# A change to a kernel

A Trainium2 kernel in raw Bass. Each change is traced through the code before it is run; then its result is given, and at the end why.

## The inputs

From the reference program:

~~~python
kernel_name = 'mk_macaron_d1_jaxref_r8_38d75e'
_drawn_inputs = setup_inputs
def setup_inputs(seed: int=0):
    np.random.seed(seed)
    _w = jnp.asarray
    def _L0_attn_setup():
        import jax, jax.numpy as jnp
        import numpy as np
        D_MODEL = 128
        Q_HEADS = 16
        KV_HEADS = 4
        HEAD_DIM = D_MODEL // Q_HEADS
        KV_DIM = HEAD_DIM * KV_HEADS
        GROUPS = Q_HEADS // KV_HEADS
        LN_EPS = 1e-05
        NEG_INF = -10000000000.0
        key = jax.random.key(seed)
        ks = jax.random.split(key, 6)
        b, n = (2, 256)
        def xavier(k, fan_in, fan_out):
            limit = np.sqrt(6.0 / (fan_in + fan_out)).astype(np.float32)
            return jax.random.uniform(k, (fan_in, fan_out), jnp.float32, -limit, limit)
        return {'x': jax.random.normal(ks[0], (b, n, D_MODEL), jnp.float32), 'Wq': xavier(ks[1], D_MODEL, D_MODEL), 'bq': jnp.zeros((D_MODEL,), jnp.float32), 'Wk': xavier(ks[2], D_MODEL, KV_DIM), 'bk': jnp.zeros((KV_DIM,), jnp.float32), 'Wv': xavier(ks[3], D_MODEL, KV_DIM), 'bv': jnp.zeros((KV_DIM,), jnp.float32), 'ln_g': jnp.ones((D_MODEL,), jnp.float32), 'ln_b': jnp.zeros((D_MODEL,), jnp.float32), 'Wo': xavier(ks[4], D_MODEL, D_MODEL), 'bo': jnp.zeros((D_MODEL,), jnp.float32)}
    _L0_attn_in = _L0_attn_setup()
    def _L0_ffn_setup():
        import jax, jax.numpy as jnp
        import numpy as np
        DIM = 128
        HIDDEN = 384
        SCALE = 1.0 / 127.0
        def _dequant(w_int, dtype):
            return w_int.astype(dtype) * jnp.asarray(SCALE, dtype)
        key = jax.random.key(seed)
        k_x, k_g, k_u, k_d = jax.random.split(key, 4)
        x = jax.random.normal(k_x, (4, 256, DIM), dtype=jnp.float32)
        w_gate = jax.random.randint(k_g, (HIDDEN, DIM), -127, 128, dtype=jnp.int32)
        w_up = jax.random.randint(k_u, (HIDDEN, DIM), -127, 128, dtype=jnp.int32)
        w_down = jax.random.randint(k_d, (DIM, HIDDEN), -127, 128, dtype=jnp.int32)
        return {'x': x, 'w_gate': w_gate, 'w_up': w_up, 'w_down': w_down}
    _L0_ffn_in = _L0_ffn_setup()
    _d = {'L0_attn_x': _L0_attn_in['x'], 'L0_attn_Wq': _L0_attn_in['Wq'], 'L0_attn_bq': _L0_attn_in['bq'], 'L0_attn_Wk': _L0_attn_in['Wk'], 'L0_attn_bk': _L0_attn_in['bk'], 'L0_attn_Wv': _L0_attn_in['Wv'], 'L0_attn_bv': _L0_attn_in['bv'], 'L0_attn_ln_g': _L0_attn_in['ln_g'], 'L0_attn_ln_b': _L0_attn_in['ln_b'], 'L0_attn_Wo': _L0_attn_in['Wo'], 'L0_attn_bo': _L0_attn_in['bo'], 'L0_ffn_w_gate': _L0_ffn_in['w_gate'], 'L0_ffn_w_up': _L0_ffn_in['w_up'], 'L0_ffn_w_down': _L0_ffn_in['w_down']}
    _x0 = _d['L0_attn_x']
    _d['L0_attn_x'] = jax.random.normal(jax.random.fold_in(jax.random.key(seed), 1), (8, 512, 128), dtype=_x0.dtype)
    del _x0
    return _d
def setup_inputs(seed=0):
    import zlib
    import numpy as np
    out = dict(_drawn_inputs(seed))
    spreads = {'L0_attn_bq': (0.0, 0.8),
     'L0_attn_bk': (0.0, 0.8),
     'L0_attn_bv': (0.0, 0.8),
     'L0_attn_ln_g': (1.0, 0.6),
     'L0_attn_ln_b': (0.0, 0.8),
     'L0_attn_bo': (0.0, 0.8)}
    factors = {'L0_attn_Wq': 8.0, 'L0_attn_Wk': 8.0, 'L0_attn_Wv': 8.0, 'L0_attn_Wo': 7.215}
    for name, (base, spread) in spreads.items():
        noise = np.random.default_rng([zlib.crc32(name.encode()), seed]).standard_normal(out[name].shape)
        drawn = base * np.exp(spread * noise) if base else spread * noise
        out[name] = jnp.asarray(drawn.astype(out[name].dtype))
    for name, factor in factors.items():
        out[name] = (out[name] * factor).astype(out[name].dtype)
    return out
~~~

## The kernel

This version passes the check below.

~~~python
from contextlib import ExitStack
import numpy as np
import concourse.bass as bass
from concourse import mybir
F32 = mybir.dt.float32
F16 = mybir.dt.float16
BF16 = mybir.dt.bfloat16
I32 = mybir.dt.int32
ALU = mybir.AluOpType
ACT = mybir.ActivationFunctionType
AX = mybir.AxisListType
P = 128
ENTRIES, TOKENS, D = 8, 512, 128
TILES = TOKENS // P
G, H, HD = 4, 4, 8
KB = 32
BLOCKS = TOKENS // KB
CHUNKS = 3
HIDDEN = CHUNKS * P
EPS = 1e-5
WSCALE = 2.0 ** -7
QSCALE = float(HD) ** -0.5
TANH_SCALE = 0.5 * 128.0 / 127.0
FFN_SCALE = 0.25 * (128.0 / 127.0) ** 3
MASKED = -1e30
PROBS_RING = 8
ADDED = 9
PACK = {}
_at = 0
for _name, _n in (("wqkv", G * P + 2 * P), ("wo", D), ("ln_b", P), ("bo", D),
                  ("bq", G), ("bk", 1), ("bv", 1), ("ln_g", 1), ("ident", P), ("mask_s", P), ("mask_t", P),
                  ("eye", KB), ("block", H * HD), ("low_q", 1), ("low_k", 1), ("neg_half", TILES), ("eps", TILES), ("minus_one", TILES), ("zero", 1)):
    PACK[_name] = (_at, _at + _n)
    _at += _n
PACKED = _at
SCORE_TILES = [(t, tuple(range(h, h + n))) for t in range(BLOCKS)
               for n in ((4 if t < 4 else 2 if t < 8 else 1),) for h in range(0, H, n)]
FIRST_HALF = sum(t < BLOCKS // 2 for t, _ in SCORE_TILES)
def spread(stage, pieces, start, end, cost=None):
    cost = cost or [1] * len(pieces)
    total, at, placed = sum(cost), 0, []
    for piece, c in zip(pieces, cost):
        placed.append((start + (end - start) * at / total, (stage,) + piece))
        at += c
    return placed
def timeline():
    placed = spread("S", [("keys", 0)] + [("queries", g) for g in range(G)] + [("values", 0)], *AT_PROJECTIONS)
    scores = spread("S", [("scores", s) for s in range(len(SCORE_TILES))], *AT_SCORES,
                    [KB * (t + 1) * len(heads) + 130 for t, heads in SCORE_TILES])
    placed += scores
    placed += [(scores[FIRST_HALF][0] - 1e-6, ("S", "maxima", 0)), (AT_SCORES[1], ("S", "maxima", 1))]
    probs = spread("P", [("probs", u) for u in range(BLOCKS)], *AT_PROBS,
                   [TOKENS - KB * u + 60 for u in range(BLOCKS)])
    placed += probs
    places = [at for at, _ in probs] + [AT_PROBS[1]] * 2
    placed += [(places[u + 1] + 1e-6, ("P", "mix", u)) for u in range(BLOCKS)]
    placed += [(at, ("B",) + piece) for at, piece in AT_BACK]
    placed += [(at, ("F",) + piece) for at, piece in AT_FRONT]
    return [item for _, item in sorted(placed, key=lambda x: x[0])]
AT_PROJECTIONS = (0.0, 0.07)
AT_SCORES = (0.11, 0.97)
AT_PROBS = (0.03, 0.95)
AT_BACK = [(0.04, ("sums", 0)), (0.10, ("turn_out", 0)), (0.14, ("stats", "inner")), (0.21, ("norm", "inner")),
           (0.24, ("turn", "inner")), (0.30, ("out_proj", 0)), (0.34, ("stats", "ln3")), (0.41, ("norm", "ln3")),
           (0.45, ("turn", "ln3")), (0.52, ("hidden", 0)), (0.55, ("gated", 0)), (0.59, ("parts", 0)),
           (0.60, ("hidden", 1)), (0.63, ("gated", 1)), (0.67, ("parts", 1)),
           (0.68, ("hidden", 2)), (0.71, ("gated", 2)), (0.75, ("parts", 2)), (0.85, ("down", 0))]
AT_FRONT = [(0.01, ("stats", "ln1")), (0.08, ("norm", "ln1")), (0.12, ("turn", "ln1")),
            (0.17, ("hidden", 0)), (0.20, ("gated", 0)), (0.25, ("parts", 0)),
            (0.26, ("hidden", 1)), (0.29, ("gated", 1)), (0.35, ("parts", 1)),
            (0.36, ("hidden", 2)), (0.39, ("gated", 2)), (0.44, ("parts", 2)), (0.55, ("down", 0)), (0.60, ("carry", 0)),
            (0.61, ("stats", "ln2")), (0.70, ("norm", "ln2")), (0.80, ("turn", "ln2"))]
def work_uses(item):
    stage, what, k = item
    n = {"keys": 1, "queries": 1, "values": 1, "scores": 1, "sums": 1, "turn_out": 2, "turn": 1,
         "hidden": 2, "down": 1, "out_proj": 1}.get(what, 0)
    return [(stage, what, k, j) for j in range(n)]
SCORE_BANKS, OTHER_BANKS = 2, 2
WORK = SCORE_BANKS + OTHER_BANKS
ST_BANKS = 3
STAGES = "FSPB"
NORM_ON_SCALAR = ("ln1", "ln2", "inner", "ln3")
TIMELINE = timeline()
USES = [u for item in TIMELINE for u in work_uses(item)]
SLOT = {u: i % SCORE_BANKS for i, u in enumerate(u for u in USES if u[1] == "scores")}
SLOT.update({u: SCORE_BANKS + i % OTHER_BANKS for i, u in enumerate(u for u in USES if u[1] != "scores")})
PER = {s: {stage: sum(1 for u in USES if SLOT[u] == s and u[0] == stage) for stage in STAGES}
       for s in range(WORK)}
UNITS = [(u, g, n) for u in range(BLOCKS) for n in (1 if TOKENS - KB * u > 256 else 2 if TOKENS - KB * u >= 128 else 4,)
         for g in range(0, G, n)]
assert len(UNITS) % ST_BANKS == 0
UNITS_UPTO = [sum(1 for v, _, _ in UNITS if v <= u) for u in range(BLOCKS)]
class Step:
    LEAD = {"F": 2, "S": 1, "P": 0, "B": -1}
    def __init__(self, b, parity):
        self.b, self.parity = b, parity
        self.before = {stage: b + lead for stage, lead in self.LEAD.items()}
        self.stages = STAGES
        if isinstance(b, int):
            self.stages = [stage for stage in STAGES if 0 <= self.before[stage] < ENTRIES]
            self.before = {stage: min(max(n, 0), ENTRIES) for stage, n in self.before.items()}
    def items(self):
        return [i for i in TIMELINE if i[0] in self.stages]
    def upto(self, stage, per, k):
        return self.before[stage] * per + k
    def work(self, use):
        s = SLOT[use]
        rank = sum(1 for u in USES[:USES.index(use) + 1] if SLOT[u] == s and u[0] in self.stages)
        return self.work_before(s) + rank
    def work_before(self, slot):
        if isinstance(self.b, int):
            return sum(n * PER[slot][stage] for stage, n in self.before.items())
        return self.b * sum(PER[slot].values()) + sum(PER[slot][stage] * lead for stage, lead in self.LEAD.items())
def wait_for(eng, sem, value):
    if not isinstance(value, int) or value > 0:
        eng.wait_ge(sem, value)
def macaron(nc, x, packed, wgu, wd, out):
    x_v = x.rearrange("e (i p) d -> e p i d", p=P)
    out_v = out.rearrange("e (i p) d -> e p i d", p=P)
    with ExitStack() as ctx:
        def sb(name, shape, dt=F32):
            return ctx.enter_context(nc.sbuf_tensor(name, [P] + shape, dt))
        def sem(name):
            return ctx.enter_context(nc.semaphore(name))
        params = sb("params", [PACKED])
        def par(name):
            a, z = PACK[name]
            return params[:, a:z]
        wgu_i = sb("wgu_i", [2 * HIDDEN], I32)
        wd_i = sb("wd_i", [HIDDEN], I32)
        wgu_s = sb("wgu_s", [2 * HIDDEN], F16)
        wd_s = sb("wd_s", [HIDDEN], F16)
        NQKV = G * P + 2 * P
        w_hi = sb("w_hi", [NQKV], F16)
        w_lo = sb("w_lo", [NQKV], F16)
        wo_g = sb("wo_g", [D])
        wo_hi = sb("wo_hi", [D], F16)
        wo_lo = sb("wo_lo", [D], F16)
        bo_all = sb("bo_all", [D])
        bq_s = sb("bq_s", [G])
        mask_s = sb("mask_s_b", [P], BF16)
        mask_t = sb("mask_t_b", [P], BF16)
        eye = sb("eye_b", [KB], BF16)
        ident = par("ident")
        WK, WV = G * P, G * P + P
        x_in = sb("x_in", [TILES, D])
        x_front = sb("x_front", [TILES, D])
        x_mid = sb("x_mid", [ENTRIES, TILES, D])
        x_att = sb("x_att", [TILES, D])
        y = sb("y", [TILES, D])
        ln = {}
        for name in ("ln1", "ln2", "inner", "ln3"):
            ln[name] = dict(
                bn=sb(f"{name}_bn", [TILES, 6]), mv=sb(f"{name}_mv", [TILES, 2]), rstd=sb(f"{name}_rstd", [TILES]),
                var=sb(f"{name}_var", [TILES]), s_var=sem(f"{name}_var_eps"),
                minus=sb(f"{name}_minus_rstd", [TILES]), s_minus=sem(f"{name}_minus_rstd_ready"),
                shift=sb(f"{name}_shift", [TILES]), s_shift=sem(f"{name}_shift_ready"),
                xn=sb(f"{name}_xn", [TILES, D]), hi=sb(f"{name}_hi", [TOKENS], F16), lo=sb(f"{name}_lo", [TOKENS], F16),
                s_bn=sem(f"{name}_tile_stats"), s_mv=sem(f"{name}_moments"), s_rstd=sem(f"{name}_rstd_ready"),
                s_xn=sem(f"{name}_normalised"), s_hi=sem(f"{name}_high_part"))
        gate = sb("gate", [1])
        attended = sb("attended", [TILES, D])
        ln["ln1"]["src"], ln["ln2"]["src"], ln["inner"]["src"], ln["ln3"]["src"] = x_in, x_front, attended, x_att
        ffn = {}
        for st in "FB":
            ffn[st] = dict(
                th=sb(f"{st}_th", [2, TOKENS]), a=sb(f"{st}_a", [2, TOKENS]), h=sb(f"{st}_h", [CHUNKS, TOKENS]),
                hi=sb(f"{st}_hhi", [CHUNKS, TOKENS], F16), lo=sb(f"{st}_hlo", [CHUNKS, TOKENS], F16),
                s_th=sem(f"{st}_tanh_ready"), s_hi=sem(f"{st}_hidden_high"), s_lo=sem(f"{st}_hidden_low"))
        q_hi = sb("q_hi", [2, TOKENS], F16)
        q_f = sb("q_f", [2, TOKENS])
        q_rows = sb("q_rows", [2, BLOCKS, G, KB], F16)
        k_rows = sb("k_rows", [TOKENS], F16)
        k_diag = sb("k_diag", [2, BLOCKS, H, KB], F16)
        v_turned = sb("v_turned", [TOKENS])
        v_diag = sb("v_diag", [2, BLOCKS, H * HD])
        m_all = sb("m_all", [2, H, 8])
        m_parts = sb("m_parts", [2, 2, KB], F16)
        m_turned = sb("m_turned", [2, 2, KB], F16)
        probs = sb("probs", [PROBS_RING, G, TOKENS])
        prob_sum = sb("prob_sum", [G, TOKENS])
        num_t = sb("num_t", [TOKENS])
        den_t = sb("den_t", [TOKENS])
        rden = sb("rden", [TILES * G * H])
        work = ctx.enter_context(nc.psum_tensor("work", [P, WORK, 512], F32))
        mix = ctx.enter_context(nc.psum_tensor("mix", [P, 512], F32))
        st_ps = ctx.enter_context(nc.psum_tensor("st_ps", [P, ST_BANKS, 512], F32))
        def bank(use):
            return work[:, SLOT[use], :]
        params_loaded, ints_loaded, x_loaded, y_free = sem("params_loaded"), sem("ints_loaded"), sem("x_loaded"), sem("y_free")
        weights_ready, wo_scaled, w_high, bias_product = sem("weights_ready"), sem("wo_scaled"), sem("w_high"), sem("bias_product")
        k_cleared = sem("k_diag_cleared")
        filled = [sem(f"work{s}_filled") for s in range(WORK)]
        drained = [sem(f"work{s}_drained") for s in range(WORK)]
        q_high, q_done, k_done, k_placed = sem("q_high"), sem("q_rows_ready"), sem("k_rows_ready"), sem("k_diag_ready")
        v_done = sem("v_diag_ready")
        m_high, m_split, m_turn, m_in_rows = sem("m_high"), sem("m_split"), sem("m_turned_ready"), sem("m_in_q_rows")
        st_filled, exp_done, mix_done, sum_done = sem("st_filled"), sem("exp_done"), sem("mix_done"), sem("prob_sum_done")
        num_out = sem("num_out")
        x_mid_done = sem("x_mid_done")
        SETUP = 9
        block = ctx.enter_context(nc.Block())
        def run(eng, piece):
            for b in range(-2, 1):
                step(eng, piece, Step(b, b % 2))
            with eng.Fori(1, 4, 2) as b:
                step(eng, piece, Step(b, 1))
                step(eng, piece, Step(b + 1, 0))
            for b in range(5, ENTRIES + 1):
                step(eng, piece, Step(b, b % 2))
        def st_tile(st, e, n, w):
            return st_ps[:, e % ST_BANKS, 0:n * w].rearrange("p (j w) -> p j w", w=w)
        def step(eng, piece, st):
            for item in st.items():
                piece(st, *item)
        def wait_drained(eng, st, use):
            eng.wait_ge(drained[SLOT[use]], st.work(use))
        def wait_filled(eng, st, use):
            eng.wait_ge(filled[SLOT[use]], st.work(use))
        @block.sync
        def _(sp):
            sp.dma_start(x_in[:, :, :], x_v[0]).then_inc(x_loaded, 16)
            sp.dma_start(params[:, :], packed).then_inc(params_loaded, 16)
            sp.dma_start(wgu_i[:, :], wgu).then_inc(ints_loaded, 16)
            sp.dma_start(wd_i[:, :], wd).then_inc(ints_loaded, 16)
            def piece(st, stage, what, k):
                if (stage, what) == ("F", "down") and (not isinstance(st.b, int) or st.b + 3 < ENTRIES):
                    wait_drained(sp, st, (stage, what, k, 0))
                    sp.dma_start(x_in[:, :, :], x_v[bass.ds(st.b + 3, 1)].rearrange("a p i d -> p (a i) d")
                                 ).then_inc(x_loaded, 16)
                if what == "maxima":
                    sp.wait_ge(m_turn, st.upto("S", 2, k + 1))
                    for g in range(G):
                        for part in range(2):
                            row = 3 * HD + part
                            sp.dma_start(
                                q_rows[row:row + 3 * KB + 1:KB, 1 - st.parity, 8 * k:8 * k + 8, g, :],
                                m_turned[KB * g:KB * g + KB, k, part, :]).then_inc(m_in_rows, 16)
                if (stage, what) == ("B", "down"):
                    wait_drained(sp, st, (stage, what, k, 0))
                    sp.dma_start(out_v[bass.ds(st.b - 1, 1)].rearrange("a p i d -> p (a i) d"), y[:, :, :]
                                 ).then_inc(y_free, 16)
            run(sp, piece)
            sp.wait_ge(y_free, 16 + 16 * ENTRIES)
        @block.tensor
        def _(pe):
            mm = nc.tensor.matmul
            pe.wait_ge(params_loaded, 16)
            mm(mix[:, 0:D], par("ln_b"), par("wo"), start=True, stop=True).then_inc(bias_product, 1)
            pe.wait_ge(weights_ready, SETUP)
            pe.wait_ge(k_cleared, 1)
            def begin(st, use):
                wait_for(pe, drained[SLOT[use]], st.work(use) - 1)
                return bank(use)
            def turn_tiles(st, use, src):
                ps = begin(st, use)
                for i in range(TILES):
                    last = nc.tensor.transpose(ps[:, P * i:P * i + P], src[:, P * i:P * i + P], ident)
                last.then_inc(filled[SLOT[use]], 1)
            def three_passes(ps, w_a, w_b, x_a, x_b, start):
                mm(ps, w_a, x_a, start=start, stop=False, skip_group_check=True)
                mm(ps, w_a, x_b, start=False, stop=False, skip_group_check=True)
                return mm(ps, w_b, x_a, start=False, stop=True, skip_group_check=True)
            def piece(st, stage, what, k):
                uses = work_uses((stage, what, k))
                if what in ("keys", "queries", "values"):
                    x2 = ln["ln2"]
                    a = {"keys": WK, "queries": P * k, "values": WV}[what]
                    if what == "keys":
                        s = SLOT[("F", "turn", "ln2", 0)]
                        pe.wait_ge(drained[s], st.work_before(s))
                    ps = begin(st, uses[0])
                    three_passes(ps, w_hi[:, a:a + P], w_lo[:, a:a + P], x2["hi"][:, :], x2["lo"][:, :], True
                                 ).then_inc(filled[SLOT[uses[0]]], 1)
                elif what == "scores":
                    t, heads = SCORE_TILES[k]
                    n = KB * (t + 1)
                    if k == 0:
                        pe.wait_ge(q_done, st.upto("S", G, G))
                        pe.wait_ge(k_placed, st.upto("S", 1, 1))
                    ps = begin(st, uses[0])
                    for j, h in enumerate(heads):
                        mm(ps[:, n * j:n * j + n], q_rows[:, 1 - st.parity, t, :, :], k_diag[:, 1 - st.parity, 0:t + 1, h, :],
                           start=(j == 0), stop=False, skip_group_check=True)
                    diag = ps[:, 0:n * len(heads)].rearrange("p (j n) -> p j n", n=n)[:, :, n - KB:n]
                    mm(diag, mask_s[:, :], eye[:, :].unsqueeze(1).to_broadcast([P, len(heads), KB]),
                       start=False, stop=True, skip_group_check=True).then_inc(filled[SLOT[uses[0]]], 1)
                elif what == "probs":
                    if k == 0:
                        pe.wait_ge(m_in_rows, st.upto("P", 2 * 2 * G * 16, 2 * 2 * G * 16))
                    w = TOKENS - KB * k
                    for e, (u, g, n) in enumerate(UNITS):
                        if u != k:
                            continue
                        wait_for(pe, exp_done, st.upto("P", len(UNITS), e + 1 - ST_BANKS))
                        o = st_tile(st, e, n, w)
                        for j in range(n):
                            mm(o[:, j, :], k_diag[:, st.parity, u, :, :], q_rows[:, st.parity, u:BLOCKS, g + j, :],
                               start=(j == 0), stop=False, skip_group_check=True)
                        mm(o[:, :, 0:KB], mask_t[:, :], eye[:, :].unsqueeze(1).to_broadcast([P, n, KB]),
                           start=False, stop=True, skip_group_check=True).then_inc(st_filled, 1)
                elif what == "mix":
                    w = TOKENS - KB * k
                    pe.wait_ge(exp_done, st.upto("P", len(UNITS), UNITS_UPTO[k]))
                    if k == 0:
                        pe.wait_ge(v_done, st.upto("P", 1, 1))
                        wait_for(pe, num_out, st.upto("P", 1, 0))
                    for g in range(G):
                        last = mm(mix[KB * g:KB * g + KB, KB * k:TOKENS], v_diag[:, st.parity, k, :], probs[:, k % PROBS_RING, g, 0:w],
                                  start=(k == 0), stop=(k == BLOCKS - 1), skip_group_check=True)
                    last.then_inc(mix_done, 1)
                elif what == "sums":
                    pe.wait_ge(sum_done, st.upto("B", ADDED, ADDED))
                    ps = begin(st, uses[0])
                    for g in range(G):
                        mm(ps[KB * g:KB * g + KB, :], par("block"), prob_sum[:, g, :], start=True, stop=False,
                           skip_group_check=True)
                    for u in range(ADDED, BLOCKS):
                        for g in range(G):
                            last = mm(ps[KB * g:KB * g + KB, KB * u:TOKENS], par("block"),
                                      probs[:, u % PROBS_RING, g, 0:TOKENS - KB * u], start=False, stop=(u == BLOCKS - 1),
                                      skip_group_check=True)
                    last.then_inc(filled[SLOT[uses[0]]], 1)
                elif what == "turn_out":
                    pe.wait_ge(num_out, st.upto("B", 1, 1))
                    turn_tiles(st, uses[0], num_t)
                    wait_drained(pe, st, ("B", "sums", 0, 0))
                    turn_tiles(st, uses[1], den_t)
                elif what == "turn":
                    L = ln[k]
                    pe.wait_ge(L["s_xn"], st.upto(stage, 1, 1))
                    turn_tiles(st, uses[0], L["xn"][:, :, :].rearrange("p i d -> p (i d)"))
                elif what == "hidden":
                    L, F = ln["ln1" if stage == "F" else "ln3"], ffn[stage]
                    if k == 0:
                        wait_low(st, "ln1" if stage == "F" else "ln3")
                    for j in range(2):
                        ps = begin(st, uses[j])
                        w = wgu_s[:, HIDDEN * j + P * k:HIDDEN * j + P * k + P]
                        mm(ps, w, L["hi"][:, :], start=True, stop=False)
                        mm(ps, w, L["lo"][:, :], start=False, stop=True).then_inc(filled[SLOT[uses[j]]], 1)
                elif what == "down":
                    F = ffn[stage]
                    pe.wait_ge(F["s_lo"], st.upto(stage, CHUNKS, CHUNKS))
                    ps = begin(st, uses[0])
                    for i in range(TILES):
                        for c in range(CHUNKS):
                            for part in ("hi", "lo"):
                                first, stop = (i == 0 and c == 0 and part == "hi"), (c == CHUNKS - 1 and part == "lo")
                                last = mm(ps[:, P * i:P * i + P], F[part][:, c, P * i:P * i + P], wd_s[:, P * c:P * c + P],
                                          start=first, stop=stop, skip_group_check=True)
                    last.then_inc(filled[SLOT[uses[0]]], 1)
                elif what == "out_proj":
                    L = ln["inner"]
                    wait_low(st, "inner")
                    ps = begin(st, uses[0])
                    for i in range(TILES):
                        o, t = ps[:, P * i:P * i + P], slice(P * i, P * i + P)
                        mm(o, L["hi"][:, t], wo_hi[:, :], start=(i == 0), stop=False, skip_group_check=True)
                        mm(o, L["hi"][:, t], wo_lo[:, :], start=False, stop=False, skip_group_check=True)
                        last = mm(o, L["lo"][:, t], wo_hi[:, :], start=False, stop=True, skip_group_check=True)
                    last.then_inc(filled[SLOT[uses[0]]], 1)
            def wait_low(st, name):
                wait_drained(pe, st, ("F" if name == "ln1" else "B", "turn", name, 0))
            run(pe, piece)
        @block.scalar
        def _(act):
            activate = nc.scalar.activation
            act.wait_ge(weights_ready, SETUP)
            def piece(st, stage, what, k):
                uses = work_uses((stage, what, k))
                if what in ("keys", "queries"):
                    if what == "keys":
                        i, scale, bias = 0, 1.0, par("bk")
                        wait_for(act, q_done, st.upto("S", G, 0))
                    else:
                        i, scale, bias = (k + 1) % 2, QSCALE, bq_s[:, k:k + 1]
                        if k == 1:
                            act.wait_ge(k_done, st.upto("S", 1, 1))
                        elif k > 1:
                            act.wait_ge(q_done, st.upto("S", G, k - 1))
                    wait_filled(act, st, uses[0])
                    activate(q_hi[:, i, :], bank(uses[0]), ACT.Identity, bias=bias, scale=scale).then_inc(q_high, 1)
                    activate(q_f[:, i, :], bank(uses[0]), ACT.Identity, bias=bias, scale=scale
                             ).then_inc(drained[SLOT[uses[0]]], 1)
                elif what == "values":
                    wait_filled(act, st, uses[0])
                    activate(v_turned[:, :], bank(uses[0]), ACT.Identity, bias=par("bv")).then_inc(drained[SLOT[uses[0]]], 1)
                elif what == "probs":
                    w = TOKENS - KB * k
                    wait_for(act, mix_done, st.upto("P", BLOCKS, k + 1 - PROBS_RING))
                    if k >= PROBS_RING:
                        act.wait_ge(sum_done, st.upto("P", ADDED, min(max(k + 1 - PROBS_RING, 2), ADDED)))
                    elif k == 0:
                        wait_for(act, sum_done, st.upto("P", ADDED, 0))
                    for e, (u, g, n) in enumerate(UNITS):
                        if u != k:
                            continue
                        act.wait_ge(st_filled, st.upto("P", len(UNITS), e + 1))
                        activate(probs[:, k % PROBS_RING, g:g + n, 0:w], st_tile(st, e, n, w), ACT.Exp
                                 ).then_inc(exp_done, 1)
                elif what == "norm" and k in NORM_ON_SCALAR:
                    L = ln[k]
                    act.wait_ge(L["s_shift"], st.upto(stage, 1, 1))
                    for i in range(TILES):
                        last = activate(L["xn"][:, i, :], L["src"][:, i, :], ACT.Identity, bias=L["shift"][:, i:i + 1],
                                        scale=L["rstd"][:, i:i + 1])
                    last.then_inc(L["s_xn"], 1)
                elif what == "sums":
                    act.wait_ge(mix_done, st.upto("B", BLOCKS, BLOCKS))
                    nc.scalar.copy(num_t[:, :], mix[:, :]).then_inc(num_out, 1)
                    wait_filled(act, st, uses[0])
                    nc.scalar.copy(den_t[:, :], bank(uses[0])).then_inc(drained[SLOT[uses[0]]], 1)
                elif what == "turn":
                    wait_filled(act, st, uses[0])
                    nc.scalar.copy(ln[k]["hi"][:, :], bank(uses[0])).then_inc(ln[k]["s_hi"], 1)
                elif what == "hidden":
                    F = ffn[stage]
                    wait_filled(act, st, uses[0])
                    activate(F["th"][:, k % 2, :], bank(uses[0]), ACT.Tanh, scale=TANH_SCALE).then_inc(F["s_th"], 1)
                elif what == "parts":
                    F = ffn[stage]
                    wait_drained(act, st, (stage, "hidden", k, 1))
                    nc.scalar.copy(F["hi"][:, k, :], F["h"][:, k, :]).then_inc(F["s_hi"], 1)
            run(act, piece)
        @block.vector
        def _(dve):
            v = nc.vector
            dve.wait_ge(params_loaded, 16)
            v.tensor_copy(w_hi[:, :], par("wqkv")).then_inc(w_high, 1)
            v.tensor_scalar(wo_g[:, :], par("wo"), par("ln_g"), None, ALU.mult).then_inc(wo_scaled, 1)
            v.tensor_copy(mask_s[:, :], par("mask_s")).then_inc(weights_ready, 1)
            v.tensor_copy(mask_t[:, :], par("mask_t")).then_inc(weights_ready, 1)
            v.tensor_copy(eye[:, :], par("eye")).then_inc(weights_ready, 1)
            v.tensor_scalar(bq_s[:, :], par("bq"), QSCALE, None, ALU.mult).then_inc(weights_ready, 1)
            dve.wait_ge(w_high, 1)
            v.tensor_tensor(w_lo[:, :], par("wqkv"), w_hi[:, :], ALU.subtract).then_inc(weights_ready, 1)
            dve.wait_ge(wo_scaled, 1)
            v.tensor_copy(wo_hi[:, :], wo_g[:, :]).then_inc(w_high, 1)
            dve.wait_ge(w_high, 2)
            v.tensor_tensor(wo_lo[:, :], wo_g[:, :], wo_hi[:, :], ALU.subtract).then_inc(weights_ready, 1)
            dve.wait_ge(bias_product, 1)
            v.tensor_tensor(bo_all[:, :], mix[:, 0:D], par("bo"), ALU.add).then_inc(weights_ready, 1)
            dve.wait_ge(ints_loaded, 32)
            v.tensor_scalar(wgu_s[:, :], wgu_i[:, :], WSCALE, None, ALU.mult).then_inc(weights_ready, 1)
            v.tensor_scalar(wd_s[:, :], wd_i[:, :], WSCALE, None, ALU.mult).then_inc(weights_ready, 1)
            dve.wait_ge(weights_ready, SETUP)
            dve.wait_ge(k_cleared, 1)
            def piece(st, stage, what, k):
                uses = work_uses((stage, what, k))
                if what in ("keys", "queries"):
                    wait_drained(dve, st, uses[0])
                    i = 0 if what == "keys" else (k + 1) % 2
                    o, low, s = ((k_rows[:, :].rearrange("p (u c) -> p u c", c=KB), par("low_k"), k_done)
                                 if what == "keys" else (q_rows[:, 1 - st.parity, :, k, :], par("low_q"), q_done))
                    v.scalar_tensor_tensor(out=o, in0=q_hi[:, i, :].rearrange("p (u c) -> p u c", c=KB), scalar=low,
                                           in1=q_f[:, i, :].rearrange("p (u c) -> p u c", c=KB),
                                           op0=ALU.mult, op1=ALU.add).then_inc(s, 1)
                if what == "keys":
                    dve.wait_ge(k_done, st.upto("S", 1, 1))
                    for h in range(H):
                        r = slice(KB * h, KB * h + KB)
                        last = v.tensor_copy(k_diag[r, 1 - st.parity, :, h, :], k_rows[r, :].rearrange("p (u c) -> p u c", c=KB))
                    last.then_inc(k_placed, 1)
                elif what == "values":
                    wait_drained(dve, st, uses[0])
                    v.transpose(v_diag[:, 1 - st.parity, :, :].rearrange("p u c -> p (u c)"), v_turned[:, :]).then_inc(v_done, 1)
                elif what == "scores":
                    t, heads = SCORE_TILES[k]
                    n, nh = KB * (t + 1), len(heads)
                    wait_filled(dve, st, uses[0])
                    v.tensor_reduce(m_all[:, t // 8, heads[0]:heads[0] + nh, t % 8],
                                    bank(uses[0])[:, 0:n * nh].rearrange("p (j n) -> p j n", n=n), AX.X, ALU.max
                                    ).then_inc(drained[SLOT[uses[0]]], 1)
                elif what == "maxima":
                    last_tile = (FIRST_HALF if k == 0 else len(SCORE_TILES)) - 1
                    wait_drained(dve, st, ("S", "scores", last_tile, 0))
                    m = m_all[:, k, :, :].rearrange("p h t -> p (h t)")
                    v.tensor_copy(m_parts[:, k, 0, :], m).then_inc(m_high, 1)
                    dve.wait_ge(m_high, st.upto("S", 2, k + 1))
                    v.tensor_tensor(m_parts[:, k, 1, :], m, m_parts[:, k, 0, :], ALU.subtract).then_inc(m_split, 1)
                    dve.wait_ge(m_split, st.upto("S", 2, k + 1))
                    wait_for(dve, m_in_rows, st.upto("S", 4 * G * 16, 0))
                    v.transpose(m_turned[:, k, :, :].rearrange("p a c -> p (a c)"),
                                m_parts[:, k, :, :].rearrange("p a c -> p (a c)")).then_inc(m_turn, 1)
                elif what == "carry":
                    dve.wait_ge(drained[SLOT[("F", "down", 0, 0)]], st.work(("F", "down", 0, 0)))
                    v.tensor_tensor(entry(x_mid, st.b + 2), x_front[:, :, :],
                                    bo_all[:, :].unsqueeze(1).to_broadcast([P, TILES, D]), ALU.add).then_inc(x_mid_done, 1)
                elif what == "turn_out":
                    wait_filled(dve, st, uses[1])
                    v.reciprocal(rden[:, :], bank(uses[1]).rearrange("p (c d) -> p c d", d=HD)[:, :, 0]
                                 ).then_inc(drained[SLOT[uses[1]]], 1)
                    wait_drained(dve, st, uses[1])
                    v.tensor_tensor(attended[:, :, :].rearrange("p i (c d) -> p (i c) d", d=HD),
                                    bank(uses[0]).rearrange("p (c d) -> p c d", d=HD),
                                    rden[:, :].unsqueeze(2).to_broadcast([P, TILES * G * H, HD]), ALU.mult
                                    ).then_inc(drained[SLOT[uses[0]]], 1)
                elif what == "stats":
                    L = ln[k]
                    if k == "ln1":
                        dve.wait_ge(x_loaded, st.upto("F", 16, 16))
                    else:
                        wait_drained(dve, st, {"ln2": ("F", "down", 0, 0), "inner": ("B", "turn_out", 0, 0),
                                               "ln3": ("B", "out_proj", 0, 0)}[k])
                    for i in range(TILES):
                        v.bn_stats(L["bn"][:, i, :], L["src"][:, i, :]).then_inc(L["s_bn"], 1)
                    dve.wait_ge(L["s_bn"], st.upto(stage, TILES, TILES))
                    v.memset(gate[:, :], 0.0)
                    for i in range(TILES):
                        v.bn_aggr(L["mv"][:, i, :], L["bn"][:, i, :]).then_inc(L["s_mv"], 1)
                elif what == "norm" and k not in NORM_ON_SCALAR:
                    L = ln[k]
                    dve.wait_ge(L["s_rstd"], st.upto(stage, 1, 1))
                    for i in range(TILES):
                        last = v.tensor_scalar(L["xn"][:, i, :], L["src"][:, i, :], L["mv"][:, i, 0:1], L["rstd"][:, i:i + 1],
                                               ALU.subtract, ALU.mult)
                    last.then_inc(L["s_xn"], 1)
                elif what == "turn":
                    L = ln[k]
                    dve.wait_ge(L["s_hi"], st.upto(stage, 1, 1))
                    v.tensor_tensor(L["lo"][:, :], bank(uses[0]), L["hi"][:, :], ALU.subtract
                                    ).then_inc(drained[SLOT[uses[0]]], 1)
                elif what == "gated":
                    uses = work_uses((stage, "hidden", k))
                    F = ffn[stage]
                    dve.wait_ge(F["s_th"], st.upto(stage, CHUNKS, k + 1))
                    v.scalar_tensor_tensor(out=F["a"][:, k % 2, :], in0=F["th"][:, k % 2, :], scalar=1.0, in1=bank(uses[0]),
                                           op0=ALU.add, op1=ALU.mult).then_inc(drained[SLOT[uses[0]]], 1)
                    wait_filled(dve, st, uses[1])
                    wait_drained(dve, st, uses[0])
                    v.tensor_tensor(F["h"][:, k, :], F["a"][:, k % 2, :], bank(uses[1]), ALU.mult
                                    ).then_inc(drained[SLOT[uses[1]]], 1)
                elif what == "down":
                    wait_filled(dve, st, uses[0])
                    if stage == "B":
                        dve.wait_ge(y_free, 16 + st.upto("B", 16, 0))
                    else:
                        wait_for(dve, x_mid_done, st.upto("F", 1, 0))
                    o, res = (x_front, x_in) if stage == "F" else (y, x_att)
                    v.scalar_tensor_tensor(out=flat(o), in0=bank(uses[0]), scalar=FFN_SCALE, in1=flat(res),
                                           op0=ALU.mult, op1=ALU.add).then_inc(drained[SLOT[uses[0]]], 1)
                elif what == "out_proj":
                    wait_filled(dve, st, uses[0])
                    dve.wait_ge(x_mid_done, st.upto("B", 1, 1))
                    v.tensor_tensor(x_att[:, :, :], bank(uses[0]).rearrange("p (i d) -> p i d", d=D), entry(x_mid, st.b - 1),
                                    ALU.add).then_inc(drained[SLOT[uses[0]]], 1)
            def entry(t, e):
                return t[:, e] if isinstance(e, int) else t[:, bass.ds(e, 1)].rearrange("p e i d -> p (e i) d")
            def flat(t):
                return t[:, :, :].rearrange("p i d -> p (i d)")
            run(dve, piece)
        @block.gpsimd
        def _(pool):
            g_ = nc.gpsimd
            g_.memset(k_diag[:, :, :, :, :], 0.0).then_inc(k_cleared, 1)
            g_.memset(y[:, 0, 0:1], 0.0).then_inc(y_free, 16)
            pool.wait_ge(weights_ready, SETUP)
            def piece(st, stage, what, k):
                uses = work_uses((stage, what, k))
                if what == "mix" and k < ADDED:
                    w = TOKENS - KB * k
                    pool.wait_ge(exp_done, st.upto("P", len(UNITS), UNITS_UPTO[k]))
                    e = probs[:, k % PROBS_RING, :, 0:w]
                    if k == 0:
                        if "B" in st.stages:
                            wait_filled(pool, st, ("B", "sums", 0, 0))
                        g_.tensor_tensor(prob_sum[:, :, 0:KB], e[:, :, 0:KB],
                                         par("zero").unsqueeze(2).to_broadcast([P, G, KB]), ALU.add).then_inc(sum_done, 1)
                    elif k == 1:
                        g_.tensor_tensor(prob_sum[:, :, KB:TOKENS], probs[:, 0, :, KB:TOKENS], e, ALU.add).then_inc(sum_done, 1)
                    else:
                        pool.wait_ge(sum_done, st.upto("P", ADDED, k))
                        o = prob_sum[:, :, KB * k:TOKENS]
                        g_.tensor_tensor(o, o, e, ALU.add).then_inc(sum_done, 1)
                elif what == "stats":
                    L = ln[k]
                    pool.wait_ge(L["s_mv"], st.upto(stage, TILES, TILES))
                    g_.tensor_tensor(L["var"][:, :], L["mv"][:, :, 1], par("eps"), ALU.add).then_inc(L["s_var"], 1)
                    pool.wait_ge(L["s_var"], st.upto(stage, 1, 1))
                    g_.tensor_tensor(L["rstd"][:, :], L["var"][:, :], par("neg_half"), ALU.pow).then_inc(L["s_rstd"], 1)
                    if k in NORM_ON_SCALAR:
                        pool.wait_ge(L["s_rstd"], st.upto(stage, 1, 1))
                        g_.tensor_tensor(L["minus"][:, :], L["rstd"][:, :], par("minus_one"), ALU.mult).then_inc(L["s_minus"], 1)
                        pool.wait_ge(L["s_minus"], st.upto(stage, 1, 1))
                        g_.tensor_tensor(L["shift"][:, :], L["mv"][:, :, 0], L["minus"][:, :], ALU.mult).then_inc(L["s_shift"], 1)
                elif what == "parts":
                    F = ffn[stage]
                    pool.wait_ge(F["s_hi"], st.upto(stage, CHUNKS, k + 1))
                    g_.tensor_tensor(F["lo"][:, k, :], F["h"][:, k, :], F["hi"][:, k, :], ALU.subtract).then_inc(F["s_lo"], 1)
            run(pool, piece)
    return nc
def layout(inputs):
    f = {n[len("L0_attn_"):]: np.asarray(a) for n, a in inputs.items() if n.startswith("L0_attn_")}
    one = np.float32
    def rows(w, keep):
        o = np.zeros(w.shape[:-2] + (H, 4, HD), one)
        for slot in range(3):
            o[..., slot, :] = w
        return o.reshape(keep + (-1,))
    wq, wk = rows(f["Wq"].reshape(D, G, H, HD), (D,)), rows(f["Wk"].reshape(D, H, HD), (D,))
    bq = rows(f["bq"].reshape(G, H, HD), (G,)).T
    wv, bv = np.zeros((D, H, H, HD), one), np.zeros((H, H, HD), one)
    for h in range(H):
        wv[:, h, h], bv[h, h] = f["Wv"][:, HD * h:HD * h + HD], f["bv"][HD * h:HD * h + HD]
    bk = rows(f["bk"].reshape(H, HD), ())
    bk = bk.reshape(H, 4, HD)
    bk[:, 3, 0:2] = -1.0
    row = np.arange(P)
    slot = (row // HD) % 4
    a, k = np.arange(P)[:, None], np.arange(P)[None, :] % KB
    cols = {
        "wqkv": np.concatenate([wq, wk, wv.reshape(D, P)], 1), "wo": f["Wo"], "ln_b": np.repeat(f["ln_b"][:, None], P, 1),
        "bo": np.repeat(f["bo"][None], P, 0), "bv": bv.reshape(P, 1), "bq": bq, "bk": bk.reshape(P, 1),
        "ln_g": f["ln_g"][:, None], "ident": np.eye(P, dtype=one),
        "mask_s": np.where((a < KB) & (a > k), one(MASKED), one(0)),
        "mask_t": np.where((a < KB) & (a < k), one(MASKED), one(0)),
        "eye": np.eye(P, KB, dtype=one), "block": (row[:, None] // KB == np.arange(H * HD)[None] // HD).astype(one),
        "low_q": np.where(slot == 2, one(-1), one(0))[:, None], "low_k": np.where(slot == 1, one(-1), one(0))[:, None],
        "neg_half": np.full((P, TILES), -0.5, one), "eps": np.full((P, TILES), EPS, one),
        "minus_one": np.full((P, TILES), -1, one), "zero": np.zeros((P, 1), one),
    }
    packed = np.empty((P, PACKED), one)
    for name, (lo, hi) in PACK.items():
        packed[:, lo:hi] = cols[name]
    wg, wu, wd = (np.asarray(inputs["L0_ffn_" + n]) for n in ("w_gate", "w_up", "w_down"))
    wgu = np.ascontiguousarray(np.concatenate([wg, wu], 0).T)
    wd = np.ascontiguousarray(wd.T.reshape(CHUNKS, P, D).transpose(1, 0, 2).reshape(P, HIDDEN))
    return np.ascontiguousarray(f["x"]), packed, wgu, wd
def kernel(**inputs):
    import concourse.bacc as bacc
    from concourse.bass_utils import run_bass_kernel_spmd
    nc = bacc.Bacc("TRN2", target_bir_lowering=False, num_devices=1)
    arrays, args = {}, []
    for name, a in zip(("x", "packed", "wgu", "wd"), layout(inputs)):
        arrays[name] = a
        args.append(nc.dram_tensor(name, a.shape, mybir.dt.from_np(a.dtype), kind="ExternalInput").ap())
    out = nc.dram_tensor("out", (ENTRIES, TOKENS, D), F32, kind="ExternalOutput").ap()
    macaron(nc, *args, out)
    r = run_bass_kernel_spmd(nc, [arrays], core_ids=[0])
    return r.results[0]["out"]
~~~

## The check

Each version is built for the chip and then run in the instruction-level simulator with its race detector on. The run must end, and the outputs must be finite and agree with the reference within bounds. A version can fail by a data race, a semaphore race, a deadlock, NaN or inf, wrong values, a read of memory that it has not written, or a refusal by the build. The simulator fills memory that was never written with NaN and refuses most reads of bytes that still belong to an earlier tile.

## Change 1, to the kernel above

~~~diff
--- before.py
+++ after.py
@@ -62,13 +62,13 @@
 AT_PROBS = (0.03, 0.95)
 AT_BACK = [(0.04, ("sums", 0)), (0.10, ("turn_out", 0)), (0.14, ("stats", "inner")), (0.21, ("norm", "inner")),
            (0.24, ("turn", "inner")), (0.30, ("out_proj", 0)), (0.34, ("stats", "ln3")), (0.41, ("norm", "ln3")),
-           (0.45, ("turn", "ln3")), (0.52, ("hidden", 0)), (0.55, ("gated", 0)), (0.59, ("parts", 0)),
-           (0.60, ("hidden", 1)), (0.63, ("gated", 1)), (0.67, ("parts", 1)),
-           (0.68, ("hidden", 2)), (0.71, ("gated", 2)), (0.75, ("parts", 2)), (0.85, ("down", 0))]
+           (0.45, ("turn", "ln3")), (0.52, ("hidden", 0)), (0.55, ("gated", 0)),
+           (0.60, ("hidden", 1)), (0.63, ("gated", 1)),
+           (0.68, ("hidden", 2)), (0.71, ("gated", 2)), (0.85, ("down", 0))]
 AT_FRONT = [(0.01, ("stats", "ln1")), (0.08, ("norm", "ln1")), (0.12, ("turn", "ln1")),
-            (0.17, ("hidden", 0)), (0.20, ("gated", 0)), (0.25, ("parts", 0)),
-            (0.26, ("hidden", 1)), (0.29, ("gated", 1)), (0.35, ("parts", 1)),
-            (0.36, ("hidden", 2)), (0.39, ("gated", 2)), (0.44, ("parts", 2)), (0.55, ("down", 0)), (0.60, ("carry", 0)),
+            (0.17, ("hidden", 0)), (0.20, ("gated", 0)),
+            (0.26, ("hidden", 1)), (0.29, ("gated", 1)),
+            (0.36, ("hidden", 2)), (0.39, ("gated", 2)), (0.55, ("down", 0)), (0.60, ("carry", 0)),
             (0.61, ("stats", "ln2")), (0.70, ("norm", "ln2")), (0.80, ("turn", "ln2"))]
 def work_uses(item):
     stage, what, k = item
@@ -76,6 +76,8 @@
          "hidden": 2, "down": 1, "out_proj": 1}.get(what, 0)
     return [(stage, what, k, j) for j in range(n)]
 SCORE_BANKS, OTHER_BANKS = 2, 2
+UP_ON_GPSIMD = (("F", 0), ("F", 1), ("F", 2), ("B", 0), ("B", 1), ("B", 2))
+UPS = {stage: [k for s, k in UP_ON_GPSIMD if s == stage] for stage in "FB"}
 WORK = SCORE_BANKS + OTHER_BANKS
 ST_BANKS = 3
 STAGES = "FSPB"
@@ -129,7 +131,7 @@
         wgu_i = sb("wgu_i", [2 * HIDDEN], I32)
         wd_i = sb("wd_i", [HIDDEN], I32)
         wgu_s = sb("wgu_s", [2 * HIDDEN], F16)
-        wd_s = sb("wd_s", [HIDDEN], F16)
+        wd_s = sb("wd_s", [HIDDEN])
         NQKV = G * P + 2 * P
         w_hi = sb("w_hi", [NQKV], F16)
         w_lo = sb("w_lo", [NQKV], F16)
@@ -164,9 +166,9 @@
         ffn = {}
         for st in "FB":
             ffn[st] = dict(
-                th=sb(f"{st}_th", [2, TOKENS]), a=sb(f"{st}_a", [2, TOKENS]), h=sb(f"{st}_h", [CHUNKS, TOKENS]),
-                hi=sb(f"{st}_hhi", [CHUNKS, TOKENS], F16), lo=sb(f"{st}_hlo", [CHUNKS, TOKENS], F16),
-                s_th=sem(f"{st}_tanh_ready"), s_hi=sem(f"{st}_hidden_high"), s_lo=sem(f"{st}_hidden_low"))
+                th=sb(f"{st}_th", [2, TOKENS]), h=sb(f"{st}_h", [CHUNKS, TOKENS]),
+                up=sb(f"{st}_up", [CHUNKS, TOKENS]), s_h=sem(f"{st}_hidden_ready"),
+                s_th=sem(f"{st}_tanh_ready"))
         q_hi = sb("q_hi", [2, TOKENS], F16)
         q_f = sb("q_f", [2, TOKENS])
         q_rows = sb("q_rows", [2, BLOCKS, G, KB], F16)
@@ -217,6 +219,8 @@
             eng.wait_ge(drained[SLOT[use]], st.work(use))
         def wait_filled(eng, st, use):
             eng.wait_ge(filled[SLOT[use]], st.work(use))
+        def entry(t, e):
+            return t[:, e] if isinstance(e, int) else t[:, bass.ds(e, 1)].rearrange("p e i d -> p (e i) d")
         @block.sync
         def _(sp):
             sp.dma_start(x_in[:, :, :], x_v[0]).then_inc(x_loaded, 16)
@@ -341,14 +345,17 @@
                         mm(ps, w, L["lo"][:, :], start=False, stop=True).then_inc(filled[SLOT[uses[j]]], 1)
                 elif what == "down":
                     F = ffn[stage]
-                    pe.wait_ge(F["s_lo"], st.upto(stage, CHUNKS, CHUNKS))
+                    n = len(UPS[stage])
+                    if n:
+                        pe.wait_ge(F["s_h"], st.upto(stage, n, n))
+                    if n < CHUNKS:
+                        k_last = max(c for c in range(CHUNKS) if c not in UPS[stage])
+                        wait_drained(pe, st, (stage, "hidden", k_last, 1))
                     ps = begin(st, uses[0])
                     for i in range(TILES):
                         for c in range(CHUNKS):
-                            for part in ("hi", "lo"):
-                                first, stop = (i == 0 and c == 0 and part == "hi"), (c == CHUNKS - 1 and part == "lo")
-                                last = mm(ps[:, P * i:P * i + P], F[part][:, c, P * i:P * i + P], wd_s[:, P * c:P * c + P],
-                                          start=first, stop=stop, skip_group_check=True)
+                            last = mm(ps[:, P * i:P * i + P], F["h"][:, c, P * i:P * i + P], wd_s[:, P * c:P * c + P],
+                                      start=(i == 0 and c == 0), stop=(c == CHUNKS - 1), skip_group_check=True)
                     last.then_inc(filled[SLOT[uses[0]]], 1)
                 elif what == "out_proj":
                     L = ln["inner"]
@@ -418,10 +425,9 @@
                     F = ffn[stage]
                     wait_filled(act, st, uses[0])
                     activate(F["th"][:, k % 2, :], bank(uses[0]), ACT.Tanh, scale=TANH_SCALE).then_inc(F["s_th"], 1)
-                elif what == "parts":
-                    F = ffn[stage]
-                    wait_drained(act, st, (stage, "hidden", k, 1))
-                    nc.scalar.copy(F["hi"][:, k, :], F["h"][:, k, :]).then_inc(F["s_hi"], 1)
+                    if (stage, k) in UP_ON_GPSIMD:
+                        wait_filled(act, st, uses[1])
+                        nc.scalar.copy(F["up"][:, k, :], bank(uses[1])).then_inc(drained[SLOT[uses[1]]], 1)
             run(act, piece)
         @block.vector
         def _(dve):
@@ -483,10 +489,6 @@
                     wait_for(dve, m_in_rows, st.upto("S", 4 * G * 16, 0))
                     v.transpose(m_turned[:, k, :, :].rearrange("p a c -> p (a c)"),
                                 m_parts[:, k, :, :].rearrange("p a c -> p (a c)")).then_inc(m_turn, 1)
-                elif what == "carry":
-                    dve.wait_ge(drained[SLOT[("F", "down", 0, 0)]], st.work(("F", "down", 0, 0)))
-                    v.tensor_tensor(entry(x_mid, st.b + 2), x_front[:, :, :],
-                                    bo_all[:, :].unsqueeze(1).to_broadcast([P, TILES, D]), ALU.add).then_inc(x_mid_done, 1)
                 elif what == "turn_out":
                     wait_filled(dve, st, uses[1])
                     v.reciprocal(rden[:, :], bank(uses[1]).rearrange("p (c d) -> p c d", d=HD)[:, :, 0]
@@ -525,12 +527,13 @@
                     uses = work_uses((stage, "hidden", k))
                     F = ffn[stage]
                     dve.wait_ge(F["s_th"], st.upto(stage, CHUNKS, k + 1))
-                    v.scalar_tensor_tensor(out=F["a"][:, k % 2, :], in0=F["th"][:, k % 2, :], scalar=1.0, in1=bank(uses[0]),
+                    v.scalar_tensor_tensor(out=F["h"][:, k, :], in0=F["th"][:, k % 2, :], scalar=1.0, in1=bank(uses[0]),
                                            op0=ALU.add, op1=ALU.mult).then_inc(drained[SLOT[uses[0]]], 1)
-                    wait_filled(dve, st, uses[1])
-                    wait_drained(dve, st, uses[0])
-                    v.tensor_tensor(F["h"][:, k, :], F["a"][:, k % 2, :], bank(uses[1]), ALU.mult
-                                    ).then_inc(drained[SLOT[uses[1]]], 1)
+                    if (stage, k) not in UP_ON_GPSIMD:
+                        wait_filled(dve, st, uses[1])
+                        wait_drained(dve, st, uses[0])
+                        v.tensor_tensor(F["h"][:, k, :], F["h"][:, k, :], bank(uses[1]), ALU.mult
+                                        ).then_inc(drained[SLOT[uses[1]]], 1)
                 elif what == "down":
                     wait_filled(dve, st, uses[0])
                     if stage == "B":
@@ -545,8 +548,6 @@
                     dve.wait_ge(x_mid_done, st.upto("B", 1, 1))
                     v.tensor_tensor(x_att[:, :, :], bank(uses[0]).rearrange("p (i d) -> p i d", d=D), entry(x_mid, st.b - 1),
                                     ALU.add).then_inc(drained[SLOT[uses[0]]], 1)
-            def entry(t, e):
-                return t[:, e] if isinstance(e, int) else t[:, bass.ds(e, 1)].rearrange("p e i d -> p (e i) d")
             def flat(t):
                 return t[:, :, :].rearrange("p i d -> p (i d)")
             run(dve, piece)
@@ -584,10 +585,16 @@
                         g_.tensor_tensor(L["minus"][:, :], L["rstd"][:, :], par("minus_one"), ALU.mult).then_inc(L["s_minus"], 1)
                         pool.wait_ge(L["s_minus"], st.upto(stage, 1, 1))
                         g_.tensor_tensor(L["shift"][:, :], L["mv"][:, :, 0], L["minus"][:, :], ALU.mult).then_inc(L["s_shift"], 1)
-                elif what == "parts":
+                elif what == "gated" and (stage, k) in UP_ON_GPSIMD:
                     F = ffn[stage]
-                    pool.wait_ge(F["s_hi"], st.upto(stage, CHUNKS, k + 1))
-                    g_.tensor_tensor(F["lo"][:, k, :], F["h"][:, k, :], F["hi"][:, k, :], ALU.subtract).then_inc(F["s_lo"], 1)
+                    for j in range(2):
+                        wait_drained(pool, st, (stage, "hidden", k, j))
+                    g_.tensor_tensor(F["h"][:, k, :], F["h"][:, k, :], F["up"][:, k, :], ALU.mult
+                                     ).then_inc(F["s_h"], 1)
+                elif what == "carry":
+                    wait_drained(pool, st, ("F", "down", 0, 0))
+                    g_.tensor_tensor(entry(x_mid, st.b + 2), x_front[:, :, :],
+                                     bo_all[:, :].unsqueeze(1).to_broadcast([P, TILES, D]), ALU.add).then_inc(x_mid_done, 1)
             run(pool, piece)
     return nc
 def layout(inputs):
~~~

### Trace

1. Hunks in order.
 - Timelines: every `parts` item goes, for F and B.
 - `UP_ON_GPSIMD` names all six (stage, k) pairs, so `UPS["F"]` and `UPS["B"]` are both [0, 1, 2].
 - `wd_s` goes from F16 to F32.
 - `ffn`: `a`, `hi`, `lo`, `s_hi` and `s_lo` go; `up` [3, 512] F32 and `s_h` come.
 - `entry` moves to the outer scope.
 - PE `down` waits `s_h`, then runs 12 fp32 matmuls instead of 24 fp16 ones.
 - Scalar `parts` goes; scalar `hidden` now copies `bank(uses[1])` to `up` and increments that bank's `drained`.
 - Vector `carry` goes; `gated` writes `h` directly and skips the second multiply.
 - GpSimd: `parts` becomes an in-place `gated` multiply on `h`, and `carry` moves here.

2. Build rules. The `down` operands are `F["h"]` F32 [128,128] and `wd_s` F32 [128,128], output 128 columns of one bank, so both operands share a dtype. `wd_s` is written by `v.tensor_scalar(wd_s[:, :], wd_i[:, :], WSCALE, ...)`, int32 to fp32, which is exact. GpSimd touches `h`, `up`, `x_front`, `bo_all` and `x_mid`, all SBUF; the Trainium skill bars GpSimd from PSUM, and the PSUM copy is on the scalar engine, which may read it. SBUF per partition: `a` -8192, `hi` and `lo` -12288, `up` +12288, `wd_s` +768, so it shrinks by 7424 bytes. Two semaphores fewer. No remaining line names `a`, `hi`, `lo`, `s_hi` or `s_lo` of `ffn`; `L["hi"]` and `L["lo"]` belong to `ln`.

3. Slots. `parts` had no entry in `work_uses`, so `USES`, `SLOT` and `PER` are unchanged. The two uses of one `hidden` are consecutive among non-score uses, so they hold banks 2 and 3 in some order. Each still gets exactly one drain: `uses[0]` by the vector `scalar_tensor_tensor`, `uses[1]` by the scalar copy. Since `(stage, k) not in UP_ON_GPSIMD` is never true, there is no double increment. `begin` waits for `work(use) - 1`, so increments within one slot are serial even though different engines make them.

4. Removed wait: scalar `parts` had `wait_drained(act, st, (stage, "hidden", k, 1))`. Does anything else hold `th[0]`, written at k=0 and again at k=2, until the vector engine has read it? Act k=2 waits for the fill of hidden 2. PE reaches that after hidden 1, whose two `begin` calls cover banks 2 and 3 and wait for every earlier drain in each, hidden 0's `uses[0]` included. That drain is the increment of the instruction reading `th[0]`. From k=2 to the next trip's k=0, PE `down` sits between and waits `s_h`, which GpSimd raises only after `wait_drained(... j)` for both j. `th[1]` from one trip to the next is covered by that same wait.

5. `h` is single per chunk. Writer order in one trip: vector (th+1)*gate, drain of `uses[0]`; GpSimd waits both drains, multiplies in place, increments `s_h`; PE waits `s_h`. First F trip, b=-2: `before["F"]` is 0, target 3, and three increments come. At b=1 before is 3 and the target 12; at b=5 before is 7, target 24, the last F trip. For B, b=1 has target 3 and b=8 has target 24. Can the vector engine overwrite `h` on the next trip while PE still reads? Its own `down` item ran `wait_filled(dve, st, uses[0])` first, and PE's last matmul raises that fill; the skill states matmuls complete in program order. GpSimd's accesses precede it through `s_h`.

6. `up[k]` is rewritten by the scalar engine a trip later. That copy follows `wait_filled(act, st, uses[1])` of the new hidden, which PE issues after the old `down`, itself behind all three `s_h` increments. The GpSimd read is therefore finished. F and B have separate buffers.

7. PSUM. While the vector engine reads `bank(uses[0])`, the scalar engine copies the other bank. The tanh on `uses[0]` is complete before the vector read by `s_th`. PE re-enters either bank only after its drain, so no two engines share a bank.

8. `carry` on GpSimd. It reads `x_front` after `wait_drained(pool, st, ("F", "down", 0, 0))`, raised by the vector instruction that writes it. Previously the vector engine made both this read and the next `x_front` write. Now is it held? The F branch of `down` has `wait_for(dve, x_mid_done, st.upto("F", 1, 0))`: at b=-1 that is 1, at b=1 it is 3, exactly the earlier carries. The consumer `out_proj` waits `st.upto("B", 1, 1)`: at b=1, 1, entry 0; at b=8, 8, entry 7. Each `x_mid` entry is written once, b+2 running 0 to 7. `bo_all` is covered by `weights_ready` at GpSimd's start. The loop form uses `bass.ds(e, 1)`, the same expression the vector engine used, and `entry` is defined before both blocks.

9. Deadlock. Act now blocks at `hidden` for `uses[1]`; PE's second `begin` needs the slot's previous use drained. Every previous drain must lie at an earlier item. Between hidden and gated: F 0.17–0.20, 0.26–0.29 and 0.36–0.39 contain no other non-score use; B 0.52–0.55, 0.60–0.63 and 0.68–0.71 hold only `carry`, `stats` and `norm`. B `gated` 0 and F `down` tie at 0.55; the sort is stable and B is appended first, so gated precedes. GpSimd's `gated` needs Act's earlier item and the vector engine's same item; `carry` needs the vector `down` at 0.55. `mix` sums wait only on probabilities placed earlier. All edges point backward, including the `x_mid_done` wait on a previous trip.

10. Other uses of the lost Act wait. `xn`, `num_t` and `den_t` rewrites rest on fills or `mix_done` raised by PE after it has read them: `num_t` needs the last mix of the prior trip, late in the timeline, after `turn_out` at 0.10. `ln` `hi` is rewritten after a `turn` fill that PE issues behind the old matmuls that read it. None of these used `parts`.

11. Values. Before, h = (th+1)*gate*up, split into fp16 halves; now the same product feeds an fp32 matmul with the same `FFN_SCALE`. `start` is set only at i=0, c=0; later column groups find their bits clear and overwrite, then add.

12. Weighing. No fault was found. The riskiest new access is GpSimd's read of `x_front` against the next F `down`, closed by `wait_for(dve, x_mid_done, st.upto("F", 1, 0))`; next is the reuse of `th[0]`, closed by the `begin` waits of hidden 1. The version should pass.

Verdict before the run: it passes the check (chance of passing: 91 in 100).

### Result

The version passed the check.

## Why change 1 passed

A near version failed with a data race:

~~~text
RaceCondition: Single-core race (core 0)
WRITE(F_a) without proper synchronization with prior op READ(F_a) which is Pool instruction #12, but this WRITE is only synchronized with Pool instructions through #11.
Prior Instruction I-7088 :  PL TensorTensor wait:S[work3_drained]>=2 out=[dt.float32@F_h_set:[[1536, 128], [1, 512]]] in=[dt.float32@F_a_set:[[1024, 128], [1, 512]], dt.float32@F_up_set:[[1024, 128], [1, 512]]] op=AluOpType.mult  update:S[F_hidden_ready]++1
[cut]
~~~

From that version to this one (the hunks that bear on the fault; one other is left out):

~~~diff
--- before.py
+++ after.py
@@ -167,6 +167,6 @@
         for st in "FB":
             ffn[st] = dict(
-                th=sb(f"{st}_th", [2, TOKENS]), a=sb(f"{st}_a", [2, TOKENS]), h=sb(f"{st}_h", [CHUNKS, TOKENS]),
-                up=sb(f"{st}_up", [2, TOKENS]), s_h=sem(f"{st}_hidden_ready"),
+                th=sb(f"{st}_th", [2, TOKENS]), h=sb(f"{st}_h", [CHUNKS, TOKENS]),
+                up=sb(f"{st}_up", [CHUNKS, TOKENS]), s_h=sem(f"{st}_hidden_ready"),
                 s_th=sem(f"{st}_tanh_ready"))
         q_hi = sb("q_hi", [2, TOKENS], F16)
@@ -530,10 +528,10 @@
                     F = ffn[stage]
                     dve.wait_ge(F["s_th"], st.upto(stage, CHUNKS, k + 1))
-                    v.scalar_tensor_tensor(out=F["a"][:, k % 2, :], in0=F["th"][:, k % 2, :], scalar=1.0, in1=bank(uses[0]),
+                    v.scalar_tensor_tensor(out=F["h"][:, k, :], in0=F["th"][:, k % 2, :], scalar=1.0, in1=bank(uses[0]),
                                            op0=ALU.add, op1=ALU.mult).then_inc(drained[SLOT[uses[0]]], 1)
                     if (stage, k) not in UP_ON_GPSIMD:
                         wait_filled(dve, st, uses[1])
                         wait_drained(dve, st, uses[0])
-                        v.tensor_tensor(F["h"][:, k, :], F["a"][:, k % 2, :], bank(uses[1]), ALU.mult
+                        v.tensor_tensor(F["h"][:, k, :], F["h"][:, k, :], bank(uses[1]), ALU.mult
                                         ).then_inc(drained[SLOT[uses[1]]], 1)
                 elif what == "down":
@@ -592,5 +590,5 @@
                     for j in range(2):
                         wait_drained(pool, st, (stage, "hidden", k, j))
-                    g_.tensor_tensor(F["h"][:, k, :], F["a"][:, k % 2, :], F["up"][:, UPS[stage].index(k) % 2, :], ALU.mult
+                    g_.tensor_tensor(F["h"][:, k, :], F["h"][:, k, :], F["up"][:, k, :], ALU.mult
                                      ).then_inc(F["s_h"], 1)
                 elif what == "carry":
~~~

It holds because each Pool operand in the hidden product now has one buffer per chunk. The easiest break is the vector engine overwriting a buffer that Pool still reads.

The near version wrote `F["a"][:, k % 2, :]`, a ring of two. The vector write at k=2 reuses the slot of k=0. It waits for `F["s_th"]`, and behind that for drains made by the vector and scalar engines; none of these shows that Pool has finished. The message reports this: a WRITE(F_a) unsynchronised with the READ(F_a) of Pool instruction #12, whose output is F_h. The writing instruction is cut; k=2 against k=0 is likely.

Here the vector engine writes `F["h"][:, k, :]` and Pool multiplies in place. Within a trip no chunk is written again by the vector engine. Across trips there is a chain: Pool's `.then_inc(F["s_h"], 1)`, PE's `pe.wait_ge(F["s_h"], st.upto(stage, n, n))`, the `down` fill, and the vector engine's `wait_filled(dve, st, uses[0])`. The three-chunk `up` rests on the same PE wait, through the next hidden fill.

The deciding rule comes from the code and the message: a drain by another engine that has not waited for Pool, directly or through a chain, does not release a buffer that Pool reads.

On a chip. No chip run of this version is shown, and a pass in the simulator leaves that open.

The trace in hindsight. The forecast was right. Step 5 decided it, with step 6 for `up`; both recount correctly (targets 3, 12, 24 for F and 3, 24 for B).

Step 9 has false words: the B windows "hold only `carry`, `stats` and `norm`". `probs` 6 and then `mix` 5 lie at about 0.541, and `probs` 7 and then `mix` 6 at about 0.607, inside two of those windows; `scores` items fall in the windows too. The `probs` and `mix` items take no `work` slot and the `scores` items use the other two banks, so the conclusion stands. Its words that the `mix` sums "wait only on probabilities placed earlier" are false too: at k=0 Pool also runs `wait_filled(pool, st, ("B", "sums", 0, 0))`, and from k=2 it waits for `sum_done`. Both are raised by items placed earlier, so no cycle arises. The other counts hold: 7424 bytes saved, 12 matmuls against 24, `x_mid_done` targets 1 and 3.

The pass settles, for the simulator, the moved `carry` and the reuse of `th`.

To carry over. When a product moves to another engine, check that every ring buffer it reads is released by that engine's own completion, directly or through a chain; drains made by other engines do not cover it.
